# A change to a kernel

A Trainium2 kernel in Tile. Each change is traced through the code before it is run; then its result is given, and at the end why.

## The inputs

From the reference program:

~~~python
kernel_name = 'mk_macaron_d1_jaxref_r8_032874'
_drawn_inputs = setup_inputs
def setup_inputs(seed: int=0):
    np.random.seed(seed)
    _w = jnp.asarray
    def _L0_attn_setup():
        import jax, jax.numpy as jnp
        import numpy as np
        BATCH, SEQ, D_MODEL, N_HEADS, D_HEAD = (2, 256, 256, 16, 128)
        ATTN_SCALE = np.sqrt(D_HEAD).astype(np.float32)
        IGNORE = jnp.float32(-100000.0)
        key = jax.random.key(seed)
        ks = jax.random.split(key, 5)
        init = 1.0 / np.sqrt(D_MODEL)
        return {'x': jax.random.normal(ks[0], (BATCH, SEQ, D_MODEL), jnp.float32), 'W_Q': jax.random.normal(ks[1], (N_HEADS, D_MODEL, D_HEAD), jnp.float32) * init, 'W_K': jax.random.normal(ks[2], (N_HEADS, D_MODEL, D_HEAD), jnp.float32) * init, 'W_V': jax.random.normal(ks[3], (N_HEADS, D_MODEL, D_HEAD), jnp.float32) * init, 'W_O': jax.random.normal(ks[4], (N_HEADS, D_HEAD, D_MODEL), jnp.float32) * init, 'b_Q': jnp.zeros((N_HEADS, D_HEAD), jnp.float32), 'b_K': jnp.zeros((N_HEADS, D_HEAD), jnp.float32), 'b_V': jnp.zeros((N_HEADS, D_HEAD), jnp.float32), 'b_O': jnp.zeros((D_MODEL,), jnp.float32)}
    _L0_attn_in = _L0_attn_setup()
    def _L0_ffn_setup():
        import jax, jax.numpy as jnp
        import numpy as np
        H = 256
        E = 8
        TOP_K = 2
        I_MOE = 176
        I_SH = 704
        BS, NT = (2, 64)
        key = jax.random.key(seed)
        ks = jax.random.split(key, 7)
        s = lambda d: (1.0 / np.sqrt(d)).astype(np.float32)
        return {'hidden_states': jax.random.normal(ks[0], (BS, NT, H), jnp.float32), 'gate_w': jax.random.normal(ks[1], (E, H), jnp.float32) * s(H), 'w1': jax.random.normal(ks[2], (E, 2 * I_MOE, H), jnp.float32) * s(H), 'w2': jax.random.normal(ks[3], (E, H, I_MOE), jnp.float32) * s(I_MOE), 'shared_gate_up_w': jax.random.normal(ks[4], (2 * I_SH, H), jnp.float32) * s(H), 'shared_down_w': jax.random.normal(ks[5], (H, I_SH), jnp.float32) * s(I_SH), 'shared_gate_w': jax.random.normal(ks[6], (1, H), jnp.float32) * s(H)}
    _L0_ffn_in = _L0_ffn_setup()
    _d = {'L0_attn_x': _L0_attn_in['x'], 'L0_attn_W_Q': _L0_attn_in['W_Q'], 'L0_attn_W_K': _L0_attn_in['W_K'], 'L0_attn_W_V': _L0_attn_in['W_V'], 'L0_attn_W_O': _L0_attn_in['W_O'], 'L0_attn_b_Q': _L0_attn_in['b_Q'], 'L0_attn_b_K': _L0_attn_in['b_K'], 'L0_attn_b_V': _L0_attn_in['b_V'], 'L0_attn_b_O': _L0_attn_in['b_O'], 'L0_ffn_gate_w': _L0_ffn_in['gate_w'], 'L0_ffn_w1': _L0_ffn_in['w1'], 'L0_ffn_w2': _L0_ffn_in['w2'], 'L0_ffn_shared_gate_up_w': _L0_ffn_in['shared_gate_up_w'], 'L0_ffn_shared_down_w': _L0_ffn_in['shared_down_w'], 'L0_ffn_shared_gate_w': _L0_ffn_in['shared_gate_w']}
    _x0 = _d['L0_attn_x']
    _d['L0_attn_x'] = jax.random.normal(jax.random.fold_in(jax.random.key(seed), 1), (4, 256, 256), dtype=_x0.dtype)
    del _x0
    return _d
def setup_inputs(seed=0):
    import zlib
    import numpy as np
    out = dict(_drawn_inputs(seed))
    spreads = {'L0_attn_b_Q': (0.0, 0.1),
     'L0_attn_b_K': (0.0, 0.1),
     'L0_attn_b_V': (0.0, 0.1),
     'L0_attn_b_O': (0.0, 0.1)}
    factors = {}
    for name, (base, spread) in spreads.items():
        noise = np.random.default_rng([zlib.crc32(name.encode()), seed]).standard_normal(out[name].shape)
        drawn = base * np.exp(spread * noise) if base else spread * noise
        out[name] = jnp.asarray(drawn.astype(out[name].dtype))
    for name, factor in factors.items():
        out[name] = (out[name] * factor).astype(out[name].dtype)
    return out
~~~

## The kernel

This version passes the check below. Parts that the changes do not touch are left out, as marked.

~~~python
import math
from contextlib import ExitStack
import concourse.bass as bass
import concourse.tile as tile
from concourse import mybir
from concourse.masks import make_identity
from concourse._compat import with_exitstack
F32 = mybir.dt.float32
F32R = mybir.dt.float32r
BF16 = mybir.dt.bfloat16
I32 = mybir.dt.int32
AF = mybir.ActivationFunctionType
ALU = mybir.AluOpType
AX = mybir.AxisListType
P = 128
B, S, D = 4, 256, 256
H, DH = 16, 128
E, IM, ISH = 8, 176, 704
NT = B * S // P
TPB = 4
NB = NT // TPB
TB = TPB * P
DC = D // P
GU = 2 * IM
REST = IM - P
HALF = 64
NSC = ISH // P
GH = 2
NG = H // GH
SLOT_TILES = 2 * NT + E - 1
NEG = -1.0e30
LN_EPS = 1e-5
SCALE = 1.0 / math.sqrt(DH)
CONSTS = {
    "ident": P, "before": P, "iota": P, "mask": 3 * P, "rank": NT * E, "thr": E * NT,
    "edge": SLOT_TILES + 1, "tok": 2 * NT,
}
@with_exitstack
def tile_macaron(
    ctx: ExitStack,
    tc: tile.TileContext,
    x,
    w_route,
    w_gu,
# ... lines 45 to 57 stand in the diff
):
    nc = tc.nc
    const = ctx.enter_context(tc.tile_pool(name="const", bufs=1))
    work = ctx.enter_context(tc.tile_pool(name="work", bufs=2))
    small = ctx.enter_context(tc.tile_pool(name="small", bufs=1))
    psum = ctx.enter_context(tc.tile_pool(name="psum", bufs=2, space=bass.MemoryType.PSUM))
    dram = ctx.enter_context(tc.tile_pool(name="dram", bufs=1, space=bass.MemoryType.DRAM))
    def ps_a(name):
        return psum.tile([P, 512], F32, tag="a", name=name, bufs=4)
    def ps_b(name):
# ... lines 68 to 70 left out
    normed = dram.tile([B * S, D], F32, name="normed")
    results = dram.tile([SLOT_TILES * P, D], F32, name="results")
    def keep(name, shape, dtype=F32):
        return const.tile(list(shape), dtype, tag=name, name=name)
# ... lines 75 to 88 left out
    def area(name, phase, size, dtype):
        return work.tile([P, size], dtype, tag=name, name=f"{name}_{phase}", bufs=1)
    def area_a(phase):
        t = area("area_a", phase, E * DC * GU, F32R)
        if phase != 2:
            m["w1lo"] = t.rearrange("p (e i) -> p e i", e=E)
            m["w1lo_flat"] = t
            return
        m["wqk0"] = [[carve(t, (q * 2 + i) * W, [DC, GH * DH]) for i in range(2)] for q in range(2)]
        m["wo"] = [carve(t, (4 + i) * W, [GH, D]) for i in range(2)]
        m["wv"] = [carve(t, (6 + i) * W, [DC, GH * DH]) for i in range(2)]
        m["z"] = [[carve(t, 8 * W + i * TB, [TB]) for i in range(2)]]
    def area_b(phase):
        t1 = area("area_b1", phase, 6 * TB, F32R)
# ... lines 103 to 106 left out
        m["wqk1"] = [[carve(t1, (q * 2 + i) * W, [DC, GH * DH]) for i in range(2)] for q in range(2)]
        m["z"].append([carve(t1, 4 * W + i * TB, [TB]) for i in range(2)])
        m["v"] = [carve(t2, 2 * b * TB, [TPB, GH * DH]) for b in range(2)]
        m["aT"] = [carve(t2, 4 * TB, [3 * P])]
    def area_c(phase):
        t1 = area("area_c1", phase, 2688, F32 if phase == 2 else F32R)
        t2 = area("area_c2", phase, 1536, F32)
        if phase == 2:
            m["q"] = [carve(t1, b * TB, [TB]) for b in range(2)]
            m["k"] = [carve(t1, (2 + b) * TB, [TB]) for b in range(2)]
            m["aT"].append(carve(t1, 4 * TB, [3 * P]))
            m["s"] = [carve(t2, b * 3 * P, [3, P]) for b in range(4)]
            return
        m["xgT"] = [[carve(t1, (b * 2 + i) * D, [DC, P]) for i in range(2)] for b in range(3)]
        m["hT"] = [carve(t1, 1536 + b * 384, [2, P]) for b in range(3)]
        m["hL"] = [carve(t1, 1536 + b * 384 + 256, [P]) for b in range(3)]
        m["xg"] = [carve(t2, b * D, [D]) for b in range(4)]
        m["y"] = [carve(t2, 1024 + b * D, [D]) for b in range(2)]
        J = SLOT_TILES
        m["past"] = carve(t2, 0, [2 * NT, J + 1])
# ... lines 127 to 139 stand in the diff
        at += size
    ident = part["ident"]
    mask = part["mask"].rearrange("p (b k) -> p b k", k=P)
    rank = part["rank"].rearrange("p (t e) -> p t e", e=E)
    thr = part["thr"].rearrange("p (e j) -> p e j", e=E)
    tok = part["tok"].rearrange("p (i t) -> p i t", i=2)
    def split(raw, hi, lo, lo_eng=None):
        nc.scalar.copy(hi, raw)
        (lo_eng or nc.vector).tensor_tensor(lo, raw, hi, ALU.subtract)
    def staged(name, shape, src, queue):
        t = work.tile(shape, F32, tag="stage", name=name, bufs=3)
        queue.dma_start(t, src)
        return t
    half = keep("half", [P, TPB])
    nc.gpsimd.memset(half, -0.5)
# ... lines 155 to 185 stand in the diff
    nc.gpsimd.memset(ones, 1.0)
    hid = [keep(f"hid{i}", [P, 2 * P]) for i in range(2)]
    for t in hid:
# ... lines 189 to 237 stand in the diff
            nc.sync.dma_start(
                normed[blk * TB : (blk + 1) * TB, :].rearrange("(t p) d -> p t d", p=P), t
            )
    def turn(blk, n):
        pts = [ps_b(f"lnp_{n}_{blk}_{dc}") for dc in range(DC)]
        for dc in range(DC):
            for tt in range(TPB):
                nc.tensor.transpose(
                    pts[dc][:, tt * P : (tt + 1) * P], xn[n, blk][:, tt, dc * P : (dc + 1) * P], ident
                )
            nc.scalar.copy(xT[blk][0][:, dc, :], pts[dc])
            nc.vector.tensor_tensor(xT[blk][1][:, dc, :], pts[dc], xT[blk][0][:, dc, :], ALU.subtract)
    lg = {}
    lT = {}
    def stat(n, name, shape=(P, NT), dt=F32):
        return small.tile(list(shape), dt, tag=name, name=f"{name}_{n}")
    def logits(blk, n):
        pl = ps_b(f"pl_{n}_{blk}")
        for dc in range(DC):
            passes(pl, [w[:, dc, :] for w in wr], [t[:, dc, :] for t in xT[blk]], dc == 0, dc == DC - 1)
        lT[blk] = work.tile([P, TB], F32, tag="h", name=f"lT_{n}_{blk}")
        nc.vector.tensor_copy(lT[blk][: E + 1, :], pl[: E + 1, :])
    def logits_turn(blk, n):
        if blk == 0:
            lg[n] = stat(n, "lg", (P, NT, E + 1))
        pt = ps_b(f"plt_{n}_{blk}")
        for tt in range(TPB):
            nc.tensor.transpose(
                pt[:, tt * 16 : tt * 16 + E + 1], lT[blk][: E + 1, tt * P : (tt + 1) * P],
                ident[: E + 1, : E + 1],
            )
        nc.vector.tensor_copy(
            lg[n][:, blk * TPB : (blk + 1) * TPB, :],
            pt[:, : TPB * 16].rearrange("p (t e) -> p t e", e=16)[:, :, : E + 1],
        )
    def route(n):
        lo = lg[n][:, :, :E]
        oh = stat(n, "oh", (P, 2, NT, E))
        gates = stat(n, "gates", (P, 3, NT))
        def spread(t):
            return t.unsqueeze(2).to_broadcast([P, NT, E])
        def first_max(src, k, oh_k):
            m = stat(n, f"m{k}")
            nc.vector.tensor_reduce(m, src, AX.X, ALU.max)
            eq = stat(n, "eq", (P, NT, E))
            nc.vector.tensor_tensor(eq, src, spread(m), ALU.is_equal)
            nc.vector.tensor_mul(eq, eq, rank)
            r = stat(n, "r")
            nc.vector.tensor_reduce(r, eq, AX.X, ALU.max)
            nc.vector.tensor_tensor(oh_k, eq, spread(r), ALU.is_equal)
            return m
        m1 = first_max(lo, 1, oh[:, 0])
        rest = stat(n, "rest", (P, NT, E))
        nc.vector.scalar_tensor_tensor(rest, oh[:, 0], -3.0e38, lo, ALU.mult, ALU.add)
        m2 = first_max(rest, 2, oh[:, 1])
# ... lines 293 to 298 stand in the diff
            pr[:, : (NT + 1) * E], before, both.rearrange("p t e -> p (t e)"), start=True, stop=False
        )
        for t in range(NT):
            nc.tensor.matmul(
                pr[:, (t + 1) * E : (NT + 1) * E].rearrange("p (t e) -> p t e", e=E),
                ones,
                both[:, t : t + 1, :].to_broadcast([P, NT - t, E]),
                start=False,
                stop=t == NT - 1,
            )
        rk = stat(n, "rk", (P, NT + 1, E))
        nc.vector.tensor_copy(rk, pr[:, : (NT + 1) * E].rearrange("p (t e) -> p t e", e=E))
        more = stat(n, "more", (P, E, NT))
        nc.vector.tensor_tensor(
            more, rk[:, NT, :].unsqueeze(2).to_broadcast([P, E, NT]), thr, ALU.is_gt
        )
        nt_e = stat(n, "nt_e", (P, E))
        nc.vector.tensor_reduce(nt_e, more, AX.X, ALU.add)
# ... lines 317 to 328 left out
        slot = stat(n, "slot", (P, 2 * NT))
        nc.vector.tensor_reduce(slot, atk.rearrange("p k t e -> p (k t) e"), AX.X, ALU.add)
        J = SLOT_TILES
        past = m["past"]
        nc.vector.tensor_tensor(
            past,
            slot.unsqueeze(2).to_broadcast([P, 2 * NT, J + 1]),
            part["edge"].unsqueeze(1).to_broadcast([P, 2 * NT, J + 1]),
            ALU.is_ge,
        )
        tiles = stat(n, "tiles", (P, 2 * NT))
        nc.vector.tensor_reduce(tiles, past, AX.X, ALU.add)
        place = stat(n, "place", (P, 2 * NT))
        nc.vector.scalar_tensor_tensor(place, tiles, -float(P), slot, ALU.mult, ALU.add)
        nc.vector.tensor_scalar(place, place, float(P), None, ALU.add)
        yield gates, None, None
        nc.vector.tensor_tensor(past[:, :, :J], past[:, :, :J], past[:, :, 1:], ALU.subtract)
        here = m["here"]
        for i in range(2):
            for k in range(2):
                ts = slice(k * NT, (k + 1) * NT)
                nc.vector.tensor_tensor(
# ... lines 351 to 363 stand in the diff
        yield gates, None, None
        pi = ps_b(f"pi_{n}")
# ... lines 366 to 372 stand in the diff
            nc.vector.tensor_reduce(
                token, pi[:, : 2 * J].rearrange("p (i j) -> p j i", i=2), AX.X, ALU.add
            )
        done = stat(n, "done", (1, J, E))
        nc.vector.tensor_scalar(end[0:1], end[0:1], float(P), None, ALU.mult)
        nc.vector.tensor_tensor(
            done, end[0:1].unsqueeze(1).to_broadcast([1, J, E]),
            part["edge"][0:1, :J].unsqueeze(2).to_broadcast([1, J, E]), ALU.is_le,
        )
        ex = stat(n, "ex", (1, J))
        nc.vector.tensor_reduce(ex, done, AX.X, ALU.add)
        expert = stat(n, "expert", (1, J), I32)
# ... lines 385 to 395 stand in the diff
            out=m["xg"][j % 4],
            out_offset=None,
            in_=normed[:, :],
            in_offset=bass.IndirectOffsetOnAxis(ap=token[:, j : j + 1], axis=0),
            bounds_check=B * S - 1,
            oob_is_err=True,
        )
    def expert_a(n, j):
        pt = ps_b(f"pxg_{n}_{j}")
        for dc in range(DC):
            nc.tensor.transpose(
                pt[:, dc * P : (dc + 1) * P], m["xg"][j % 4][:, dc * P : (dc + 1) * P], ident
            )
        pt3 = pt[:, :D].rearrange("p (c t) -> p c t", c=DC)
        t = m["xgT"][j % 3]
        nc.scalar.copy(t[0], pt3)
        nc.vector.tensor_tensor(t[1], pt3, t[0], ALU.subtract)
    w1f = w1hi.rearrange("p e i -> p (e i)")
    w2f = [w.rearrange("p e c d -> p (e c d)") for w in w2]
# ... lines 415 to 418 left out
        for dc in range(DC):
# ... lines 420 to 433 left out
    def expert_c(n, j):
        ph = ps_c(f"ph_{n}_{j}")
# ... lines 436 to 440 left out
        nc.scalar.copy(t.rearrange("p c t -> p (c t)"), ph[:, : 2 * P])
        nc.vector.tensor_tensor(m["hL"][j % 3], ph[:, :P], t[:, 0, :], ALU.subtract)
        nc.vector.tensor_tensor(t[HALF:, 1, :], ph[HALF:, P : 2 * P], t[HALF:, 1, :], ALU.subtract)
    def expert_d(n, j):
        e = chosen[j]
        py = ps_a(f"py_{n}_{j}")
        at = [bass.ds(e * (2 * D) + c * D, D) for c in range(2)]
        t = m["hT"][j % 3]
        passes(py[:, :D], (t[:, 0, :], m["hL"][j % 3]), [w[:, at[0]] for w in w2f], True, False)
        for i in range(2):
            nc.tensor.matmul(py[:, :D], t[:, 1, :], w2f[i][:, at[1]], start=False, stop=i == 1)
# ... lines 452 to 472 stand in the diff
            nc.vector.scalar_tensor_tensor(
                xx, back[t, k], gates[:, k, t : t + 1], xx, ALU.mult, ALU.add
            )
    def shared_up(blk, n):
        xs = xT[blk]
        for i, c in enumerate((NSC, *range(NSC))):
            nm = f"{n}_{blk}_{c}"
            last = c == NSC
            ps = []
            for k in range(1 if last else 2):
                p = ps_a(f"psh_{nm}_{k}")
                for dc in range(DC):
                    passes(
                        p, [w[:, 2 * c + k, dc, :] for w in wsgu], [t[:, dc, :] for t in xs],
                        dc == 0, dc == DC - 1,
                    )
                ps.append(p)
                if k == 0 and not last:
                    yield
            h = work.tile([P, TB], F32, tag="h", name=f"h_{nm}")
            hi = m["hid"][0 if last else 2 * c + 1]
            if last:
                up = slice(HALF, P)
                nc.scalar.activation(h[up], ps[0][:HALF], AF.Silu)
                nc.vector.tensor_mul(h[up], h[up], ps[0][up])
                nc.vector.tensor_copy(hi[up], h[up])
                nc.scalar.copy(hi[:HALF], hi[up])
                nc.vector.tensor_tensor(hi[up], h[up], hi[up], ALU.subtract)
            else:
                nc.scalar.activation(h, ps[0], AF.Silu)
                nc.vector.tensor_mul(h, h, ps[1])
                split(h, hi, m["hid"][2 * c + 2])
            yield
    def shared_down(blk, n, tt, gates):
        cols = slice(tt * P, (tt + 1) * P)
        po = ps_c(f"pso_{n}_{blk}_{tt}")
        for i in range(2):
            nc.tensor.matmul(
                po[:, :D], m["hid"][0][:, cols], wsdown[i][:, NSC, :], start=i == 0, stop=False
            )
        for c in range(NSC):
            passes(
                po[:, :D], [t[:, cols] for t in m["hid"][2 * c + 1 : 2 * c + 3]],
                [w[:, c, :] for w in wsdown], False, c == NSC - 1,
            )
# ... lines 518 to 542 stand in the diff
    units = [(g, blk, j) for g in range(NG) for blk in range(NB) for j in range(GH)]
    def project(i, name):
        g, blk, j = units[i]
        h = g * GH + j
        w = m[f"wqk{g % 2}"]["qk".index(name)]
        pp = ps_a(f"p{name}_{blk}_{h}")
        for dc in range(DC):
            passes(
                pp, [t[:, dc, j * DH : (j + 1) * DH] for t in w], [t[:, dc, :] for t in xT[blk]],
                dc == 0, dc == DC - 1,
            )
        if name == "q":
            nc.scalar.activation(m["q"][i % 2], pp, AF.Identity, bias=bq[:, h : h + 1])
        else:
            nc.vector.tensor_scalar(m["k"][i % 2], pp, bk[:, h : h + 1], None, ALU.add)
    def values(i, b):
        g, blk, _ = units[i]
        pv = ps_a(f"pv_{blk}_{g}_{b}")
# ... lines 561 to 571 left out
    def scores(i, b):
        o = b * S
        nm = f"{i}_{b}"
# ... lines 575 to 610 left out
        g, blk, j = units[i]
# ... lines 612 to 623 left out
    def project_out(i, b):
        g, blk, _ = units[i]
# ... lines 626 to 635 left out
    def attention_step(i, extra=()):
        extra = dict(extra)
# ... lines 638 to 653 left out
        def others(b):
            if j == 0 and i > 0:
                project_out(i - 2, b)
            elif j == 1 and nxt:
                values(nxt, b)
        others(0)
        turn_scores(i, 0)
        turn_scores(i, 1)
        do(3)
        others(1)
# ... lines 664 to 711 stand in the diff
                expert_c(n, j - 1)
            if j + 2 < J:
# ... lines 714 to 830 stand in the diff
    from concourse.bass_utils import run_bass_kernel_spmd
    a = {n.removeprefix("L0_"): np.asarray(v) for n, v in inputs.items()}
    w1 = a["ffn_w1"].transpose(2, 0, 1)
    w1 = w1.reshape(DC, P, E, GU).transpose(1, 2, 0, 3)
    sgu = a["ffn_shared_gate_up_w"]
    g, u = sgu[:ISH], sgu[ISH:]
    n = NSC * P
    chunks = np.stack([g[:n].reshape(NSC, P, D), u[:n].reshape(NSC, P, D)], axis=1)
# ... lines 839 to 858 stand in the diff
    consts = {
        "ident": np.eye(P),
        "before": row[:, None] < row[None, :],
        "iota": np.tile(row, (P, 1)),
        "mask": np.concatenate([NEG * (row[:, None] < row[None, :] - o) for o in (0, P, 0)], axis=1),
        "rank": np.tile(E - np.arange(E), (P, NT)),
        "thr": np.tile(P * np.arange(NT), (P, E)),
        "edge": np.tile(P * np.arange(SLOT_TILES + 1), (P, 1)),
        "tok": np.concatenate([row[:, None].repeat(NT, axis=1), np.tile(P * np.arange(NT), (P, 1))], axis=1),
    }
    arrays["consts"] = np.concatenate([consts[n] for n in CONSTS], axis=1).astype(np.float32)
    arrays = {f"in_{n}": np.ascontiguousarray(v) for n, v in arrays.items()}
    nc = bacc.Bacc("TRN2", target_bir_lowering=False, num_devices=1)
    args = [
        nc.dram_tensor(n, v.shape, mybir.dt.from_np(v.dtype), kind="ExternalInput").ap()
        for n, v in arrays.items()
    ]
    out = nc.dram_tensor("out", (B * S, D), F32, kind="ExternalOutput").ap()
# ... lines 877 to 880 left out
~~~

## The check

Each version is built for the chip and then run in the instruction-level simulator with its race detector on. The run must end, and the outputs must be finite and agree with the reference within bounds. A version can fail by a data race, a semaphore race, a deadlock, NaN or inf, wrong values, a read of memory that it has not written, or a refusal by the build. The simulator fills memory that was never written with NaN and refuses most reads of bytes that still belong to an earlier tile. Tile gives a tile its slot at its first write; tiles of one tag take their slots in the order in which the code first writes them, while other ready work may be reordered; a deadlock over slots is found when the kernel is built. The race detector takes semaphore waits and drains, with what follows from them, as order. Queue order serves between TensorE's matmuls and transposes, except in the row-tile case below; on another engine it does not order a compute instruction's write after an earlier compute instruction's read, whatever the distance. It also counts as data races, when nothing orders them, two engines on one PSUM bank and 32-partition quadrant, reads included; two matmuls from different row tiles of one tiling mode into one bank and quadrant; and two Pool instructions in which different Q7 cores both read or both write the same 16 partitions, the cores being counted from each operand's start partition. A wait on an engine's compute instruction covers its earlier compute instructions. Most reads of SBUF or PSUM bytes last written under another tensor's name are refused, padding included.

## Change 1, to the kernel above

~~~diff
--- before.py
+++ after.py
@@ -45,13 +45,8 @@
     w_down,
     w_sgu,
     w_sdown,
-    w_q,
-    w_k,
-    w_v,
-    w_o,
-    b_q,
-    b_k,
-    b_v,
+    w_heads,
+    b_qkv,
     b_o,
     consts,
     out,
@@ -127,13 +122,10 @@
         m["here"] = carve(t2, 2 * NT * (J + 1), [2, 2 * NT, J], BF16)
         m["at"] = carve(t2, 1024, [2, NT, E])
     xt = [keep(f"x{blk}", [P, TPB, D]) for blk in range(NB)]
-    def load_x(blk):
-        for tt in range(TPB):
-            t = blk * TPB + tt
-            nc.sync.dma_start(xt[blk][:, tt, :], x[t * P : (t + 1) * P, :])
-    load_x(0)
+    def load_x(blk, t0, t1):
+        rows = slice((blk * TPB + t0) * P, (blk * TPB + t1) * P)
+        nc.sync.dma_start(xt[blk][:, t0:t1, :], x[rows, :].rearrange("(t p) d -> p t d", p=P))
     cst = keep("cst", [P, sum(CONSTS.values())])
-    nc.sync.dma_start(cst, consts)
     part, at = {}, 0
     for name, size in CONSTS.items():
         part[name] = cst[:, at : at + size]
@@ -155,31 +147,19 @@
     wr = [keep(f"wr{i}", [P, DC, P], F32R) for i in range(2)]
     for i in range(2):
         nc.gpsimd.memset(wr[i].bitcast(F32), 0.0)
-    raw = staged("wr_raw", [P, DC, E + 1], w_route, nc.scalar)
-    split(raw, wr[0][:, :, : E + 1], wr[1][:, :, : E + 1])
+    def router_weights():
+        raw = staged("wr_raw", [P, DC, E + 1], w_route, nc.sync)
+        split(raw, wr[0][:, :, : E + 1], wr[1][:, :, : E + 1])
     wsgu = [keep(f"wsgu{i}", [P, 11, DC, P], F32R) for i in range(2)]
     def sgu_weights(c):
         n = slice(c, min(c + 2, 11))
-        raw = staged(f"sgu{c}", [P, n.stop - n.start, DC, P], w_sgu[:, n], nc.scalar)
+        raw = staged(f"sgu{c}", [P, n.stop - n.start, DC, P], w_sgu[:, n], nc.sync)
         split(raw, wsgu[0][:, n], wsgu[1][:, n])
     wsdown = [keep(f"wsdown{i}", [P, NSC + 1, D], F32R) for i in range(2)]
-    nc.gpsimd.memset(wsdown[1][HALF:, NSC, :].bitcast(F32), 0.0)
     def sdown_weights(c):
-        if c < NSC:
-            n = slice(c, min(c + 2, NSC))
-            raw = staged(
-                f"sdown{c}", [P, n.stop - c, D],
-                w_sdown[n.start * P : n.stop * P, :].rearrange("(c p) d -> p c d", p=P), nc.sync,
-            )
-            split(raw, wsdown[0][:, n], wsdown[1][:, n])
-            return
-        raw = work.tile([P, D], F32, tag="stage", name="sdown_half", bufs=3)
-        for i in range(2):
-            nc.sync.dma_start(raw[i * HALF : (i + 1) * HALF, :], w_sdown[NSC * P :, :])
-        nc.scalar.copy(wsdown[0][:, NSC, :], raw)
-        nc.vector.tensor_tensor(
-            wsdown[1][:HALF, NSC, :], raw[:HALF], wsdown[0][:HALF, NSC, :], ALU.subtract
-        )
+        n = slice(c, c + 2)
+        raw = staged(f"sdown{c}", [P, 2, D], w_sdown[:, n], nc.sync)
+        split(raw, wsdown[0][:, n], wsdown[1][:, n])
     one8 = keep("one8", [P, E])
     nc.gpsimd.memset(one8, 1.0)
     ones = keep("ones", [P, P], BF16)
@@ -189,49 +169,41 @@
         nc.gpsimd.memset(t[:, P:], 0.0)
     w1hi = keep("w1hi", [P, E, DC * GU], F32R)
     w2 = [keep(f"w2{i}", [P, E, 2, D], F32R) for i in range(2)]
-    for i in range(2):
-        nc.gpsimd.memset(w2[i][:, :, 1, :].bitcast(F32), 0.0)
     before = keep("before", [P, P], BF16)
     def gu_weights(n, e, lo_eng):
         raw = staged(f"w1_{n}_{e}", [P, DC * GU], w_gu[:, e, :], nc.sync)
         if n == 1:
             nc.scalar.copy(w1hi[:, e], raw)
         lo_eng.tensor_tensor(m["w1lo"][:, e], raw, w1hi[:, e], ALU.subtract)
-    def down_weights(e):
-        es = slice(e, e + 1)
-        raw = work.tile([P, 1, 2, D], F32, tag="stage", name=f"w2_{e}", bufs=3)
-        nc.sync.dma_start(raw[:, :, 0, :], w_down[es, :P, :].rearrange("e p d -> p e d"))
-        for i in range(2):
-            nc.sync.dma_start(
-                raw[i * HALF : i * HALF + REST, :, 1, :],
-                w_down[es, P:, :].rearrange("e p d -> p e d"),
-            )
-        split(raw[:, :, 0, :], w2[0][:, es, 0, :], w2[1][:, es, 0, :])
-        for i in range(2):
-            rows = slice(i * HALF, i * HALF + REST)
-            nc.scalar.copy(w2[0][rows, es, 1, :], raw[rows, :, 1, :])
-        nc.vector.tensor_tensor(
-            w2[1][:REST, es, 1, :], raw[:REST, :, 1, :], w2[0][:REST, es, 1, :], ALU.subtract
-        )
+    def down_weights(e, lo_eng):
+        raw = staged(f"w2_{e}", [P, 2, D], w_down[e], nc.sync)
+        split(raw, w2[0][:, e], w2[1][:, e], lo_eng)
     def passes(ps, ws, xs, start, stop):
         for i, (a, b) in enumerate(((0, 0), (0, 1), (1, 0))):
             nc.tensor.matmul(ps, ws[a], xs[b], start=start and i == 0, stop=stop and i == 2)
     xT = [[keep(f"xT{blk}{i}", [P, DC, TB], F32R) for i in range(2)] for blk in range(NB)]
     xn = {}
+    mvs, rss = {}, {}
+    def stats(blk, n, tt):
+        nm = f"{n}_{blk}"
+        if tt == 0:
+            mvs[blk] = small.tile([P, TPB, 2], F32, tag="mv", name=f"mv_{nm}", bufs=2)
+        st = small.tile([P, 6], F32, tag="st", name=f"st_{nm}_{tt}", bufs=4)
+        nc.vector.bn_stats(st, xt[blk][:, tt, :])
+        return lambda: nc.vector.bn_aggr(mvs[blk][:, tt, :], st)
+    def root(blk, n):
+        rss[blk] = rs = small.tile([P, TPB], F32, tag="rs", name=f"rs_{n}_{blk}", bufs=2)
+        nc.vector.tensor_scalar(rs, mvs[blk][:, :, 1], LN_EPS, None, ALU.add)
+        nc.gpsimd.tensor_tensor(rs, rs, half, ALU.pow)
+    def measure(blk, n):
+        for f in [stats(blk, n, tt) for tt in range(TPB)]:
+            f()
+        root(blk, n)
     def norm(blk, n):
-        nm = f"{n}_{blk}"
-        mv = small.tile([P, TPB, 2], F32, tag="mv", name=f"mv_{nm}", bufs=2)
-        for tt in range(TPB):
-            st = small.tile([P, 6], F32, tag="st", name=f"st_{nm}_{tt}", bufs=2)
-            nc.vector.bn_stats(st, xt[blk][:, tt, :])
-            nc.vector.bn_aggr(mv[:, tt, :], st)
-        rs = small.tile([P, TPB], F32, tag="rs", name=f"rs_{nm}", bufs=2)
-        nc.vector.tensor_scalar(rs, mv[:, :, 1], LN_EPS, None, ALU.add)
-        nc.gpsimd.tensor_tensor(rs, rs, half, ALU.pow)
-        xn[n, blk] = t = work.tile([P, TPB, D], F32, tag="xn", name=f"xn_{nm}", bufs=1)
+        xn[n, blk] = t = work.tile([P, TPB, D], F32, tag="xn", name=f"xn_{n}_{blk}", bufs=1)
         for tt in range(TPB):
             nc.vector.tensor_scalar(
-                t[:, tt, :], xt[blk][:, tt, :], mv[:, tt, 0:1], rs[:, tt : tt + 1],
+                t[:, tt, :], xt[blk][:, tt, :], mvs[blk][:, tt, 0:1], rss[blk][:, tt : tt + 1],
                 ALU.subtract, ALU.mult,
             )
         if n != 2:
@@ -293,6 +265,11 @@
         both = stat(n, "both", (P, NT + 1, E), BF16)
         nc.vector.memset(both[:, NT, :], 0.0)
         nc.vector.tensor_tensor(both[:, :NT, :], oh[:, 0], oh[:, 1], ALU.add)
+        nc.vector.tensor_sub(gates[:, 0, :], m1, m2)
+        nc.vector.tensor_sub(gates[:, 1, :], m2, m1)
+        nc.vector.tensor_copy(gates[:, 2, :], lg[n][:, :, E])
+        nc.scalar.activation(gates, gates, AF.Tanh, scale=0.5)
+        nc.vector.tensor_scalar(gates, gates, 0.25, 0.25, ALU.mult, ALU.add)
         yield gates, None, None
         pr = ps_b(f"pr_{n}")
         nc.tensor.matmul(
@@ -351,13 +328,12 @@
                     here[:, i, ts, :], past[:, ts, :J],
                     tok[:, i, :].unsqueeze(2).to_broadcast([P, NT, J]), ALU.mult,
                 )
-        lanes = []
+        lanes = work.tile([P, 2 * NT, P], BF16, tag="xn", name=f"lanes_{n}", bufs=1)
         for k in range(2):
-            lane = work.tile([P, NT, P], BF16, tag="h", name=f"lane_{n}_{k}")
-            lanes.append(lane)
+            ts = slice(k * NT, (k + 1) * NT)
             nc.vector.tensor_tensor(
-                lane,
-                place[:, k * NT : (k + 1) * NT].unsqueeze(2).to_broadcast([P, NT, P]),
+                lanes[:, ts, :],
+                place[:, ts].unsqueeze(2).to_broadcast([P, NT, P]),
                 part["iota"].unsqueeze(1).to_broadcast([P, NT, P]),
                 ALU.is_equal,
             )
@@ -366,7 +342,7 @@
         for t in range(2 * NT):
             nc.tensor.matmul(
                 pi[:, : 2 * J].rearrange("p (i j) -> p i j", i=2),
-                lanes[t // NT][:, t % NT, :], here[:, :, t, :], start=t == 0, stop=t == 2 * NT - 1,
+                lanes[:, t, :], here[:, :, t, :], start=t == 0, stop=t == 2 * NT - 1,
             )
         token = stat(n, "token", (P, J), I32)
         with nc.allow_low_precision("whole numbers below 1024"):
@@ -385,11 +361,6 @@
         nc.vector.tensor_scalar(expert, ex, float(E - 1), None, ALU.min)
         slot_i = stat(n, "slot_i", (P, 2 * NT), I32)
         nc.vector.tensor_copy(slot_i, slot)
-        nc.vector.tensor_sub(gates[:, 0, :], m1, m2)
-        nc.vector.tensor_sub(gates[:, 1, :], m2, m1)
-        nc.vector.tensor_copy(gates[:, 2, :], lg[n][:, :, E])
-        nc.scalar.activation(gates, gates, AF.Tanh, scale=0.5)
-        nc.vector.tensor_scalar(gates, gates, 0.25, 0.25, ALU.mult, ALU.add)
         yield gates, (expert, token), slot_i
     def fetch(j, token):
         nc.gpsimd.indirect_dma_start(
@@ -452,21 +423,23 @@
         nc.scalar.copy(m["y"][j % 2], py[:, :D])
         nc.sync.dma_start(results[j * P : (j + 1) * P, :], m["y"][j % 2])
     back = {}
-    def fetch_back(blk, n, slot):
-        for tt in range(TPB):
-            t = blk * TPB + tt
-            for k in range(2):
-                back[t, k] = g = work.tile([P, D], F32, tag="back", name=f"back_{n}_{t}_{k}", bufs=4)
-                nc.gpsimd.indirect_dma_start(
-                    out=g,
-                    out_offset=None,
-                    in_=results[:, :],
-                    in_offset=bass.IndirectOffsetOnAxis(
-                        ap=slot[:, k * NT + t : k * NT + t + 1], axis=0
-                    ),
-                    bounds_check=SLOT_TILES * P - 1,
-                    oob_is_err=True,
-                )
+    def fetch_back(t, n, slot):
+        for k in range(2):
+            if t < 2:
+                g = m["xg"][2 * t + k]
+            else:
+                g = work.tile([P, D], F32, tag="back", name=f"back_{n}_{t}_{k}", bufs=4)
+            back[t, k] = g
+            nc.gpsimd.indirect_dma_start(
+                out=g,
+                out_offset=None,
+                in_=results[:, :],
+                in_offset=bass.IndirectOffsetOnAxis(
+                    ap=slot[:, k * NT + t : k * NT + t + 1], axis=0
+                ),
+                bounds_check=SLOT_TILES * P - 1,
+                oob_is_err=True,
+            )
     def combine(t, gates):
         xx = xt[t // TPB][:, t % TPB, :]
         for k in range(2):
@@ -518,25 +491,15 @@
         xx = xt[blk][:, tt, :]
         t = blk * TPB + tt
         nc.vector.scalar_tensor_tensor(xx, po[:, :D], gates[:, 2, t : t + 1], xx, ALU.mult, ALU.add)
-    bq, bk, bv = (keep(f"b{n}", [P, H]) for n in "qkv")
+    bqkv = keep("bqkv", [P, 3, H])
+    bq, bk, bv = (bqkv[:, i, :] for i in range(3))
     bo = keep("bo", [P, D])
     def biases():
-        for t, src in ((bq, b_q), (bk, b_k), (bv, b_v)):
-            nc.sync.dma_start(t, src)
+        nc.sync.dma_start(bqkv, b_qkv)
         nc.sync.dma_start(bo, b_o.partition_broadcast(P))
     raws = {}
     def load_head(g, name):
-        hs = slice(g * GH, (g + 1) * GH)
-        src = {"q": w_q, "k": w_k, "v": w_v, "o": w_o}[name]
-        raws[name] = raw = work.tile([P, DC, GH * DH], F32, tag="stage", name=f"w{name}_raw{g}", bufs=3)
-        if name == "o":
-            nc.sync.dma_start(raw, src[hs].rearrange("h p d -> p h d"))
-        else:
-            for dc in range(DC):
-                nc.sync.dma_start(
-                    raw[:, dc].rearrange("p (h e) -> p h e", h=GH),
-                    src[hs, dc * P : (dc + 1) * P, :].rearrange("h p e -> p h e"),
-                )
+        raws[name] = staged(f"w{name}_raw{g}", [P, 2, GH * DH], w_heads[g, "qkvo".index(name)], nc.sync)
     def split_head(g, name):
         w = {"q": m[f"wqk{g % 2}"][0], "k": m[f"wqk{g % 2}"][1], "v": m["wv"], "o": m["wo"]}[name]
         split(raws[name], w[0], w[1], nc.gpsimd)
@@ -664,48 +627,53 @@
         do(4)
         weigh(i)
         do(5)
-    def weave(main, extra):
-        for i, _ in enumerate(main):
-            for f in extra.get(i, ()):
-                f()
     def add_bo(blk):
         nc.vector.tensor_add(xt[blk], xt[blk], bo.unsqueeze(1).to_broadcast([P, TPB, D]))
-    def ffn_head(n, prefix, extra):
+    def up_then_down(blk, n, state):
+        yield from shared_up(blk, n)
+        for tt in range(TPB):
+            shared_down(blk, n, tt, state["gates"])
+            yield
+    def weave(main, steps, plan):
+        for i in range(steps):
+            if next(main, main) is main:
+                break
+            for f in plan.get(i, ()):
+                f()
+    def ffn(n, ahead, plan, tail_plan):
         state = {}
         def routing():
-            state["gates"], tiles, slot = next(state["steps"])
+            if "steps" not in state:
+                state["steps"] = route(n)
+            state["gates"], tiles, state["slot"] = next(state["steps"])
             if tiles:
                 state["expert"], state["token"] = tiles
-                state["slot"] = slot
-        def begin():
-            state["steps"] = route(n)
-            routing()
-        def main():
-            yield from shared_up(0, n)
-            for tt in range(TPB):
-                shared_down(0, n, tt, state["gates"])
-                yield
-        plan = {
-            0: [lambda: norm(1, n), lambda: logits(0, n)],
-            1: [lambda: turn(1, n)],
-            2: [lambda: logits_turn(0, n), lambda: logits(1, n)],
-            3: [lambda: logits_turn(1, n)],
-            4: [begin],
-            6: [routing],
-            7: [routing],
-            9: [routing, lambda: [fetch(j, state["token"]) for j in range(2)]],
-            13: [lambda: expert_a(n, 0)],
-            14: [lambda: expert_a(n, 1)],
+        def first_fetches():
+            for j in range(4):
+                fetch(j, state["token"])
+        act = {
+            "measure": lambda blk: measure(blk, n),
+            "norm": lambda blk: norm(blk, n),
+            "turn": lambda blk: turn(blk, n),
+            "logits": lambda blk: logits(blk, n),
+            "lturn": lambda blk: logits_turn(blk, n),
+            "route": lambda _: routing(),
+            "fetch": lambda _: first_fetches(),
+            "a": lambda j: expert_a(n, j),
         }
-        for k, fs in extra.items():
-            plan.setdefault(k, []).extend(fs)
-        weave(main(), plan)
-        return state
-    def experts(n, state):
+        def planned(plan):
+            return {
+                k: [f if callable(f) else (lambda f=f: act[f[0]](f[1])) for f in fs]
+                for k, fs in plan.items()
+            }
+        count = 11 + TPB
+        weave(up_then_down(0, n, state), count, planned(plan))
+        rest = up_then_down(1, n, state)
+        weave(rest, ahead, {k - count: v for k, v in planned(plan).items()})
         J = SLOT_TILES
         for j in range(J + 2):
-            if j + 2 < J:
-                fetch(j + 2, state["token"])
+            if j + 4 < J:
+                fetch(j + 4, state["token"])
             if j < J:
                 expert_b(n, j, state["expert"])
             if 1 <= j <= J:
@@ -714,117 +682,143 @@
                 expert_a(n, j + 2)
             if j >= 2:
                 expert_d(n, j - 2)
-    def ffn_tail(n, state, extra):
-        def main():
-            yield from shared_up(1, n)
-            for tt in range(TPB):
-                shared_down(1, n, tt, state["gates"])
-                yield
-        fetch_back(0, n, state["slot"])
-        weave(main(), extra)
+        weave(rest, count, tail_plan(state))
+    def also(plan, more):
+        for k, fs in more:
+            plan.setdefault(k, []).extend(fs)
+        return plan
+    def heads(g, *names):
+        return [lambda n=n: load_head(g, n) for n in names]
+    def splits(g, *names):
+        return [lambda n=n: split_head(g, n) for n in names]
     for area_x in (area_a, area_b, area_c):
         area_x(1)
+    load_x(0, 0, 2)
+    load_x(0, 2, 4)
+    measure(0, 1)
+    nc.sync.dma_start(cst[:, :P], consts[:, :P])
     sgu_weights(10)
+    router_weights()
     norm(0, 1)
-    load_x(1)
+    sgu_weights(0)
+    load_x(1, 0, 4)
+    nc.sync.dma_start(cst[:, P:], consts[:, P:])
     turn(0, 1)
-    for c in range(0, 10, 2):
-        sgu_weights(c)
-    nc.vector.tensor_copy(before, part["before"])
-    heads = lambda g, *names: [lambda n=n: load_head(g, n) for n in names]
-    splits = lambda g, *names: [lambda n=n: split_head(g, n) for n in names]
-    state = ffn_head(
-        1,
-        None,
-        {
-            1: [lambda: sdown_weights(NSC)],
-            3: [lambda: sdown_weights(0)],
-            4: [lambda: sdown_weights(2)],
-            5: [lambda: sdown_weights(4)],
-            **{6 + e: [lambda e=e: gu_weights(1, e, nc.vector if e % 2 else nc.gpsimd), lambda e=e: down_weights(e)] for e in range(E)},
-            14: [lambda: expert_a(1, 1), biases],
-        },
-    )
-    experts(1, state)
-    area_a(2)
-    gates = state["gates"]
-    com = lambda t: (lambda: combine(t, gates))
-    ffn_tail(
-        1,
-        state,
-        {
+    def tail1(state):
+        gates, slot = state["gates"], state["slot"]
+        def come(t):
+            combine(t, gates)
+            stats(t // TPB, 2, t % TPB)()
+        state1.update(state, come=come)
+        area_a(2)
+        for t in range(TPB):
+            fetch_back(t, 1, slot)
+        return {
             0: heads(0, "q", "k", "v"),
-            3: splits(0, "q"),
-            4: splits(0, "k"),
-            5: splits(0, "v") + heads(0, "o"),
-            6: [com(0)],
-            8: [com(1)],
-            9: splits(0, "o"),
-            10: [com(2)],
-            11: [com(3), lambda: fetch_back(1, 1, state["slot"]), lambda: norm(0, 2)],
-            13: [lambda: turn(0, 2)],
-        },
-    )
+            1: splits(0, "q"),
+            2: splits(0, "k"),
+            3: [lambda: come(0), *splits(0, "v"), *heads(0, "o")],
+            5: [lambda: come(1)],
+            6: splits(0, "o"),
+            7: [lambda: come(2)],
+            8: [lambda: come(3), lambda: root(0, 2)],
+            9: [lambda: [fetch_back(TPB + t, 1, slot) for t in range(TPB)], lambda: norm(0, 2)],
+            10: [lambda: turn(0, 2)],
+        }
+    state1 = {}
+    plan = {
+        0: [("measure", 1)],
+        1: [lambda: sgu_weights(2), ("norm", 1)],
+        2: [("turn", 1), ("logits", 0)],
+        3: [lambda: sgu_weights(4), ("lturn", 0)],
+        4: [("logits", 1)],
+        5: [lambda: sgu_weights(6), ("lturn", 1)],
+        6: [("route", 0), lambda: nc.vector.tensor_copy(before, part["before"])],
+        7: [lambda: sgu_weights(8)],
+        8: [("route", 0), lambda: sdown_weights(4)],
+        9: [("route", 0), lambda: sdown_weights(0)],
+        10: [lambda: sdown_weights(2)],
+        12: [("route", 0), ("fetch", 0), biases],
+        16: [("a", 0)],
+        17: [("a", 1)],
+    }
+    also(plan, [(3 + e, [lambda e=e: gu_weights(1, e, nc.gpsimd)]) for e in range(E)])
+    also(plan, [(8 + e, [lambda e=e: down_weights(e, nc.vector)]) for e in range(E)])
+    ffn(1, 3, plan, tail1)
     area_b(2)
     area_c(2)
     project(0, "q")
     project(0, "k")
     values(0, 0)
     for tt in range(TPB):
-        combine(TPB + tt, gates)
+        state1["come"](TPB + tt)
+    root(1, 2)
     values(0, 1)
     last = len(units) - 1
     for i in range(last + 1):
         g, r = divmod(i, 4)
         extra = {}
         if i == 0:
-            extra[1] = [lambda: norm(1, 2)]
-            extra[4] = [lambda: turn(1, 2), lambda: add_bo(0)]
+            extra = {1: [lambda: norm(1, 2)], 3: [lambda: turn(1, 2)], 5: [lambda: add_bo(0)]}
         if i == 1:
-            extra[4] = [lambda: add_bo(1)]
+            extra = {5: [lambda: add_bo(1)]}
         if g + 1 < NG:
-            if r == 0:
-                extra.setdefault(2, []).extend(heads(g + 1, "q", "k"))
-                extra.setdefault(5, []).extend(splits(g + 1, "q"))
-            if r == 1:
-                extra.setdefault(2, []).extend(splits(g + 1, "k"))
-                extra.setdefault(5, []).extend(heads(g + 1, "v"))
-            if r == 2:
-                extra.setdefault(2, []).extend(splits(g + 1, "v"))
-        if g > 0:
-            if r == 0:
-                extra.setdefault(4, []).extend(heads(g, "o"))
-            if r == 1:
-                extra.setdefault(1, []).extend(splits(g, "o"))
+            also(extra, {
+                0: [(2, heads(g + 1, "q", "k")), (5, splits(g + 1, "q"))],
+                1: [(2, splits(g + 1, "k")), (5, heads(g + 1, "v"))],
+                2: [(2, splits(g + 1, "v"))],
+                3: [],
+            }[r])
+        if g > 0 and r == 0:
+            also(extra, [(4, heads(g, "o"))])
+        if g > 0 and r == 1:
+            also(extra, [(1, splits(g, "o"))])
         if i == last:
-            extra[0] = [lambda: norm(0, 3)]
-            extra[4] = [lambda: turn(0, 3)]
+            extra = {
+                2: [lambda: measure(0, 3)], 4: [lambda: norm(0, 3)], 5: [lambda: turn(0, 3)]
+            }
         attention_step(i, extra)
     for b in range(2):
         project_out(last - 1, b)
     for area_x in (area_a, area_b, area_c):
         area_x(3)
-    state = ffn_head(
-        3, None, {e: [lambda e=e: gu_weights(3, e, nc.gpsimd)] for e in range(E)}
-    )
-    experts(3, state)
-    gates = state["gates"]
-    def finish(t):
-        combine(t, gates)
+    def tail3(state):
+        gates, slot = state["gates"], state["slot"]
+        def finish(t):
+            combine(t, gates)
+            if t < TPB:
+                write(t)
+        for t in range(NT):
+            fetch_back(t, 3, slot)
+        return {
+            3: [lambda: finish(0)],
+            5: [lambda: finish(1)],
+            7: [lambda: finish(2)],
+            8: [lambda: finish(3)],
+            9: [lambda: finish(4)],
+            10: [lambda: write(4), lambda: finish(5)],
+            11: [lambda: write(5), lambda: finish(6)],
+            12: [lambda: write(6), lambda: finish(7)],
+            13: [lambda: write(7)],
+        }
+    def write(t):
         nc.sync.dma_start(out[t * P : (t + 1) * P, :], xt[t // TPB][:, t % TPB, :])
-    fin = lambda t: (lambda: finish(t))
-    ffn_tail(
-        3,
-        state,
-        {
-            6: [fin(0)],
-            8: [fin(1)],
-            10: [fin(2)],
-            11: [fin(3), lambda: fetch_back(1, 3, state["slot"])],
-        },
-    )
-    for tt in range(TPB):
-        finish(TPB + tt)
+    plan = {
+        0: [("measure", 1)],
+        1: [("logits", 0)],
+        2: [("norm", 1)],
+        3: [("lturn", 0)],
+        4: [("turn", 1)],
+        5: [("logits", 1)],
+        6: [("lturn", 1)],
+        7: [("route", 0)],
+        9: [("route", 0)],
+        10: [("route", 0)],
+        13: [("route", 0), ("fetch", 0)],
+        15: [("a", 0), ("a", 1)],
+    }
+    also(plan, [(e, [lambda e=e: gu_weights(3, e, nc.gpsimd)]) for e in range(E)])
+    ffn(3, 1, plan, tail3)
 def kernel(**inputs):
     import numpy as np
     import concourse.bacc as bacc
@@ -839,20 +833,26 @@
     sgu = np.concatenate([chunks.reshape(2 * n, D), g[n:], u[n:]], axis=0)
     sgu = sgu.reshape(2 * NSC + 1, P, DC, P).transpose(3, 0, 2, 1)
     route = np.concatenate([a["ffn_gate_w"], a["ffn_shared_gate_w"]], axis=0)
+    w2 = a["ffn_w2"].transpose(0, 2, 1)
+    rest = np.pad(w2[:, P:], ((0, 0), (0, HALF - REST), (0, 0)))
+    down = np.stack([w2[:, :P], np.concatenate([rest, rest], axis=1)], axis=2)
+    sdown = a["ffn_shared_down_w"].T
+    sdown = np.concatenate([sdown, sdown[n:]], axis=0).reshape(NSC + 1, P, D).transpose(1, 0, 2)
+    heads = [
+        a[f"attn_W_{n}"].reshape(NG, GH, DC, P, DH).transpose(0, 3, 2, 1, 4).reshape(NG, P, DC, GH * DH)
+        for n in "QKV"
+    ]
+    heads.append(a["attn_W_O"].reshape(NG, GH, DH, D).transpose(0, 2, 1, 3))
+    heads = np.stack(heads, axis=1)
     arrays = {
         "x": a["attn_x"].reshape(B * S, D),
         "w_route": route.T.reshape(DC, P, E + 1).transpose(1, 0, 2),
         "w_gu": w1.reshape(P, E, DC * GU),
-        "w_down": a["ffn_w2"].transpose(0, 2, 1),
+        "w_down": down,
         "w_sgu": sgu,
-        "w_sdown": a["ffn_shared_down_w"].T,
-        "w_q": a["attn_W_Q"],
-        "w_k": a["attn_W_K"],
-        "w_v": a["attn_W_V"],
-        "w_o": a["attn_W_O"],
-        "b_q": a["attn_b_Q"].T,
-        "b_k": a["attn_b_K"].T,
-        "b_v": a["attn_b_V"].T,
+        "w_sdown": sdown,
+        "w_heads": heads,
+        "b_qkv": np.stack([a[f"attn_b_{n}"].T for n in "QKV"], axis=1),
         "b_o": a["attn_b_O"],
     }
     row = np.arange(P)
~~~

### Trace

1. Hunks in order.
 - Signature: `w_q`..`b_v` become `w_heads`, `b_qkv`.
 - `load_x` takes a tile range. The `cst` DMA is split in two and moved.
 - Router, sgu and sdown weights are staged over sync. The memsets of `wsdown[1][HALF:]` and `w2` are gone. `down_weights` uses one DMA.
 - LayerNorm is split into `stats`/`root`/`norm` (tags `mv` 2, `st` 4, `rs` 2).
 - Gates move to route stage 1. `lanes` moves from tag `h` to tag `xn` (bufs 1).
 - `fetch_back` is per tile, and t<2 lands in `m["xg"]`.
 - `bqkv` and `load_head` change layout.
 - `ffn` replaces head/experts/tail, fetches 4 ahead and starts block 1 of the shared FFN early.
 - The attention extras are re-keyed, the tails are new, and the host arrays are repacked.

2. Arguments. `arrays` order is x, w_route, w_gu, w_down, w_sgu, w_sdown, w_heads, b_qkv, b_o, consts. The new parameters are in the same order, with `out` after. The positional order agrees; the call itself is left out.

3. Host layouts.
 - W_Q (16,256,128) → (8,2,2,128,128) → transpose (0,3,2,1,4) → (8,128,2,256): partition = row within dc, columns = (head, e), as the old DMA placed them.
 - W_O (8,2,128,256) → (8,128,2,256), the old "h p d -> p h d".
 - Stacked: (8,4,128,2,256), so `w_heads[g, idx]` is [128,2,256], the tile's shape.
 - `b_qkv` is (128,3,16) and `bqkv` is [P,3,H].
 - w2: `rest` is 48 rows padded to 64 and doubled to 128; the stack gives (8,128,2,256).
 - sdown: 704+64=768 rows → (6,128,256) → (128,6,256). All match.

4. Do the removed memsets leave unwritten bytes? `split(raw, w2[0][:, e], w2[1][:, e], lo_eng)` writes all 128 partitions and both chunks, with zeros in rows 48–63 and 112–127. `sdown_weights` at c=0,2,4 writes entries 0..5 of 6. Nothing is unwritten. Rows 64–127 of the lo weights used to be zero and now hold lo. `m["hid"][0]` and `t[HALF:, 1]` hold the activation's lo there, so the sum gains lo·lo, a term of the exact product. The values stay right.

5. Generator counts. `shared_up` yields 1 for the last chunk and 2×5 for the others, 11 in all. Four `shared_down` yields make 15 = `count`. The first weave runs keys 0..14.
 - Phase 1: `rest` advances 3 with keys 15,16,17: `down_weights(7)`, a(0), a(1). Twelve yields remain; tail1's last key is 10.
 - Phase 3: `ahead` 1 runs key 15 with both a's. Fourteen yields remain, i=0..13, so `13: write(7)` runs.
 - The three early steps end after chunk 0's final yield, so no `ps_a` tile is held through the experts.

6. Weights before use. Chunk index 10 is loaded before main step 0. Indices 0,1 are read at steps 1–2 (`sgu_weights(0)` earlier), 2,3 at 3–4 (plan 1), 4,5 at 5–6 (plan 3), 6,7 at 7–8 (plan 5) and 8,9 at 9–10 (plan 7). `wsdown` is read from step 11, written at plans 8, 9, 10. gu runs in keys 3..10 and down in 8..15, all before `expert_b`. `wr` is written before logits at key 2. `before` is copied at key 6 and first read by the second route call at key 8. `cst[:, :P]` comes before `turn(0, 1)`, and the rest of `cst` before the plan starts.

7. Routing. `route` shows four yields in its printed lines. Phase 1 calls at 6,8,9,12 and phase 3 at 7,9,10,13. The logits turn of block 1 is at 5 and 6, before stage 1. Gates read m1, m2 and `lg`, all written by stage 1, and `shared_down` first reads them at step 11. `first_fetches` follows the fourth call, when `token` exists.

8. Tag `xn`, one slot: 4·256·4 = 4096 B against `lanes` 16·128·2 = 4096 B, no growth. Could a cycle form? Write order is xn(0,1), xn(1,1), lanes_1, xn(0,2), xn(1,2), xn(0,3), xn(1,3), lanes_3. Each one's readers (turn, the normed DMA, the pi matmuls) are emitted before the next first write: turn(0,1) before key 1, turn(1,1) at key 2 before lanes at 9, turn(1,3) at key 4 before lanes at 10. No cycle.

9. `st`, four slots: `measure` holds four before the first `bn_aggr`, which exactly fits. `mv` and `rs` alternate over two slots, each released by a norm emitted before the third user. `norm` reads `rss[blk]` set by `root`: (1,1) at keys 0 then 1, (0,2) at 8 then 9, (1,2) before the attention loop, (0,3) at 2 then 4, (1,3) at 0 then 2.

10. `xg` ring. `first_fetches` fills 0..3. At iteration j, `fetch(j + 4)` overwrites slot j%4, whose reader `expert_a(j)` was emitted two iterations earlier or in the plan. j=0 overwrites slot 0 after a(0); j=18 fetches 22 into slot 2 after a(18). The four early fetches cover floats 0..1023 of `area_c2`, over `past` and `here` (up to 752). The pi matmuls reading `here` precede `token`, which the gather needs. Closed by data dependence.

11. `fetch_back` into `xg`. Every `expert_a` is already emitted. combine(0), combine(1) come at tail keys 3 and 5, and `area_c(2)` is created only after `ffn` returns, so no stale tile is read. The gathers read `results` from a DRAM tile after all its writes.

12. Tag `back`, four slots. tail1: t=2,3 take all four; t=4..7 ask for eight at key 9. Four follow combines 2 and 3; t=6,7 wait for combines 4 and 5, emitted after `ffn`. Do those combines need a later gather? combine(4) needs only its own gathers, gates and xt. The parts of areas b and c that the projections before it write are held by `shared_down` and the expert steps, not by t=6,7. No cycle.

13. Areas under the early block 1. `area_a(2)` comes after the last `expert_b`. tail1 writes `wqk0`, `wv`, `wo` there. The lines binding `m["hid"]` are left out, but area_a's printed phase-1 branch binds only `w1lo` and `w1lo_flat`, and area_c's prints no `hid`. Stage tiles: q,k,v fill three, splits at 1,2,3 free them, and o is loaded at 3 after the v split.

14. xt order. In tail3, `shared_down(1, tt)` runs at i=10..13; write(4) is at 10, write(5) at 11, write(6) at 12, write(7) at 13, each after its own down step and combine. Blocks t<4 had their down step in the first weave. In tail1, stats follow each combine, and `add_bo` comes after norms 2 (keys 1 and 5). measure(0,3) runs at i=31; project_out(28) for block 0 ran at i=30. `do(3)` is printed, and key 2 was already used. turn(1,2) at key 3 follows norm at 1.

15. Engines. gpsimd gets only SBUF operands (`half`, raws, `w1lo`). No new PSUM user appears. SBUF growth is two `st` slots.

16. Weighing. The riskiest new accesses are the gathers into `m["xg"]` and the over-subscribed `back` tag. The first closes on `area_c(2)` following `ffn`, the second on combine(4) needing nothing from t=6,7. No fault was found; what remains is the left-out lines and slot scheduling. The forecast is a pass.

Verdict before the run: it passes the check (chance of passing: 88 in 100).

### Result

The version passed the check.

## Why change 1 passed

A near version deadlocked:

~~~text
DeadlockException: Deadlock detected!
Tile h_1_0_4_455 (needed by I-456, InstActivation from kernel.py::476) is waiting for a slot of tag 'h' of pool 'work' (bufs=2); all of that tag's slots are held by lane_1_0_432, lane_1_1_434.
Tile w2_3_491 (needed by I-492, InstDMACopy from kernel.py::143) is waiting for a slot of tag 'stage' of pool 'work' (bufs=3); all of that tag's slots are held by sdown2_460, w1_1_7_464, w2_2_468.
If the tiles on a line above must be live at the same time, raise bufs= for their tag or give some of them another tag.
[cut]
~~~

From that version to this one (the hunks that bear on the fault; 3 others are left out):

~~~diff
--- before.py
+++ after.py
@@ -324,11 +329,10 @@
                     tok[:, i, :].unsqueeze(2).to_broadcast([P, NT, J]), ALU.mult,
                 )
-        lanes = []
+        lanes = work.tile([P, 2 * NT, P], BF16, tag="xn", name=f"lanes_{n}", bufs=1)
         for k in range(2):
-            lane = work.tile([P, NT, P], BF16, tag="h", name=f"lane_{n}_{k}")
-            lanes.append(lane)
+            ts = slice(k * NT, (k + 1) * NT)
             nc.vector.tensor_tensor(
-                lane,
-                place[:, k * NT : (k + 1) * NT].unsqueeze(2).to_broadcast([P, NT, P]),
+                lanes[:, ts, :],
+                place[:, ts].unsqueeze(2).to_broadcast([P, NT, P]),
                 part["iota"].unsqueeze(1).to_broadcast([P, NT, P]),
                 ALU.is_equal,
@@ -339,5 +343,5 @@
             nc.tensor.matmul(
                 pi[:, : 2 * J].rearrange("p (i j) -> p i j", i=2),
-                lanes[t // NT][:, t % NT, :], here[:, :, t, :], start=t == 0, stop=t == 2 * NT - 1,
+                lanes[:, t, :], here[:, :, t, :], start=t == 0, stop=t == 2 * NT - 1,
             )
         token = stat(n, "token", (P, J), I32)
~~~

The likeliest break is the life of `lanes`. Route's third call (key 9) writes it; the fourth (key 12) reads it. Between them `shared_up(0, 1)` first writes its chunk 4 `h` tile, after key 9 and before key 10.

The near version kept both lane tiles under `tag="h"`, bufs 2. Its message says so: `h_1_0_4_455` waits while `lane_1_0_432` and `lane_1_1_434` hold both slots. Their readers, the `pi` matmuls, come later in the code; what held those back is not printed. The kernel before the change has the same overlap (third call at key 7, `h` of chunk 3 at step 8, fourth call at key 9) and passes, so the overlap alone does not force the deadlock. The `stage` line is likely downstream of the same stall.

The safe rule, from the message and Tile's slot order: a tile live across a yield should not fill a tag that the interleaved code needs. `lanes = work.tile([P, 2 * NT, P], BF16, tag="xn"` keeps it: after `norm(1, 1)` at key 1, the next `xn` tile other than `lanes` comes in `tail1`.

Two further edits, in the hunks left out above, remove faults behind the deadlock, not run. The gates were written in the fourth call, though `shared_down` at steps 11 and 12 already reads `gates[:, 2, t : t + 1]`. `write(5)`, `write(6)` and `write(7)` came at keys 10, 11 and 11, before block 1's `shared_down` for those tiles at 11, 12 and 13.

On a chip. No chip run of this version is shown, and a pass in the simulator leaves that open.

The trace in hindsight. The forecast was right. Step 8 decided it: equal 4096 B tiles and the `xn` write order show no other `xn` tile between the lanes' write and their last read. Step 7 closes the gates before step 11, and step 14 places each write after its own down step. Step 16 ranks `xg` and `back` as riskiest, while the near version broke at the lanes. Steps 2, 13 and 14 touch left-out lines (the call, the `hid` binding, the places of `do`). The pass settles those doubts for the simulator.

To carry over. When work is woven between a generator's yields, list each tile that lives across a yield, check that the interleaved code first writes no tile of its full tag, or that the last readers of the tiles holding the tag do not wait for that write, by data or by their engine's order, and check that every value the interleaved steps read has been produced by an earlier call.
